# A change to a kernel

A Trainium2 kernel in Tile for eight cores. Each change is traced through the code before it is run; then its result is given, and at the end why.

## The inputs

From the reference program:

~~~python
kernel_name = 'mk_adj_resnorm_d4_adj_r2_63b20f'
~~~

The reference program's inputs, by name, type and shape, before any split over the cores:

~~~text
x: bfloat16 [64, 128, 128]
adj: bfloat16 [64, 128, 128]
L0_gnn_W: bfloat16 [128, 256]
L0_gnn_b: bfloat16 [128]
L1_gnn_W: bfloat16 [128, 128]
L1_gnn_a: bfloat16 [256]
L2_gnn_weight: bfloat16 [128, 128]
L2_gnn_bias: bfloat16 [128]
L3_gnn_W1: bfloat16 [256, 128]
L3_gnn_b1: bfloat16 [128]
L3_gnn_W2: bfloat16 [128, 128]
L3_gnn_b2: bfloat16 [128]
L3_gnn_gamma: bfloat16 [128]
L3_gnn_beta: bfloat16 [128]
~~~

## The kernel

This version passes the check below.

~~~python
from concourse import mybir, bass
from concourse.masks import make_identity
BF = mybir.dt.bfloat16
F32 = mybir.dt.float32
AF = mybir.ActivationFunctionType
ALU = mybir.AluOpType
X = mybir.AxisListType.X
NB = 8
PCH = frozenset(c for c in range(2, 64) if (c % 2 == 0 and c not in (16, 18)) or c % 16 == 13)
FB = 7
NA = 6
EPS = 1e-5
def input_shard_spec():
    s = ("core_a", "core_b", "hbm")
    return {"x": (s, None, None), "adj": (s, None, None)}
def kernel(tc, ins, outs):
    nc = tc.nc
    V, S, G, T = nc.vector, nc.scalar, nc.gpsimd, nc.tensor
    out = outs[0]
    from contextlib import ExitStack
    with ExitStack() as es:
        cp = es.enter_context(tc.tile_pool(name="const", bufs=1))
        wp = es.enter_context(tc.tile_pool(name="work", bufs=2))
        kp = es.enter_context(tc.tile_pool(name="keep", bufs=4))
        bp = es.enter_context(tc.tile_pool(name="mf", bufs=17))
        mp = es.enter_context(tc.tile_pool(name="mt", bufs=4))
        dp = es.enter_context(tc.tile_pool(name="dram", bufs=5, space=bass.MemoryType.DRAM))
        sp = es.enter_context(tc.tile_pool(name="sq", bufs=6))
        yp = es.enter_context(tc.tile_pool(name="yps", bufs=3, space=bass.MemoryType.PSUM))
        ap = es.enter_context(tc.tile_pool(name="aps", bufs=1, space=bass.MemoryType.PSUM))
        pp = es.enter_context(tc.tile_pool(name="pps", bufs=1, space=bass.MemoryType.PSUM))
        E = mybir.EngineType
        es.enter_context(tc.manual_schedule(engines={E.PE, E.Activation, E.DVE, E.Pool}))
        st_ = {"startup": True}
        def psum(shape, dt=F32):
            if st_["startup"]:
                return yp.tile(shape, dt, name="pre", tag="y")
            return pp.tile(shape, dt, name="pre", tag="pre")
        S.preload_act_table_set("natural_log_exp_and_others")
        xs = cp.tile([128, NB, 128], BF, name="xs")
        adj = cp.tile([128, NB, 128], BF, name="adj")
        w0 = cp.tile([128, 256], BF, name="w0")
        b0r = cp.tile([1, 128], BF, name="b0r")
        w1 = cp.tile([128, 129], BF, name="w1")
        a_bc = cp.tile([128, 256], BF, name="a_bc")
        w2 = cp.tile([128, 128], BF, name="w2")
        b2l_bc = cp.tile([128, 128], BF, name="b2l_bc")
        w31 = cp.tile([128, 2, 128], BF, name="w31")
        w32 = cp.tile([128, 128], BF, name="w32")
        b31r = cp.tile([1, 128], BF, name="b31r")
        rows = cp.tile([128, 3, 128], BF, name="rows")
        cols = cp.tile([128, 2], BF, name="cols")
        D = nc.sync.dma_start
        def bc(ap, n):
            return ap.unsqueeze(0).broadcast_to([128, n])
        S.dma_start(out=w0[:], in_=ins["L0_gnn_W"][:, :])
        xT = cp.tile([128, NB, 128], BF, name="xT")
        aT = cp.tile([128, NB, 128], BF, name="aT")
        def loadT(dst, src, lo, hi):
            nc.sync.dma_start_transpose(out=dst[:, lo:hi, :].rearrange("p b n -> p (b n)"), in_=src[lo:hi].rearrange("b n d -> (b n) d"))
        loadT(xT, ins["x"], 0, 2)
        S.dma_start(out=adj[:, 0:2, :], in_=ins["adj"][0:2].rearrange("b n d -> n b d"))
        S.dma_start(out=xs[:, 0:2, :], in_=ins["x"][0:2].rearrange("b n d -> n b d"))
        loadT(aT, ins["adj"], 0, 2)
        D(out=b0r[:], in_=ins["L0_gnn_b"][:].unsqueeze(0))
        D(out=w1[:, 0:128], in_=ins["L1_gnn_W"][:, :])
        D(out=a_bc[:], in_=bc(ins["L1_gnn_a"][:], 256))
        D(out=w2[:], in_=ins["L2_gnn_weight"][:, :])
        D(out=b2l_bc[:], in_=bc(ins["L2_gnn_bias"][:], 128))
        D(out=xs[:, 2:NB, :], in_=ins["x"][2:NB].rearrange("b n d -> n b d"))
        D(out=adj[:, 2:NB, :], in_=ins["adj"][2:NB].rearrange("b n d -> n b d"))
        loadT(xT, ins["x"], 2, NB)
        loadT(aT, ins["adj"], 2, NB)
        D(out=w31[:], in_=ins["L3_gnn_W1"][:, :].rearrange("(t h) k -> h t k", t=2))
        D(out=b31r[:], in_=ins["L3_gnn_b1"][:].unsqueeze(0))
        D(out=w32[:], in_=ins["L3_gnn_W2"][:, :])
        for k, nme in enumerate(["L3_gnn_b2", "L3_gnn_gamma", "L3_gnn_beta"]):
            D(out=rows[:, k, :], in_=bc(ins[nme][:], 128))
        with nc.allow_non_contiguous_dma(reason="bias columns"):
            D(out=cols[:, 0:1], in_=ins["L3_gnn_b1"][:].unsqueeze(1))
            D(out=cols[:, 1:2], in_=ins["L3_gnn_b2"][:].unsqueeze(1))
        ident = cp.tile([128, 128], BF, name="ident")
        make_identity(nc, ident[:])
        ones1 = cp.tile([1, 128], BF, name="ones1")
        V.memset(ones1[:], 1.0)
        onesd = cp.tile([128, 128], BF, name="onesd")
        V.memset(onesd[:], 1.0 / 128)
        sel = cp.tile([128, 128], BF, name="sel")
        V.memset(sel[:], 0.0)
        V.memset(sel[:, 63:64], 1.0 / 128)
        epsc = cp.tile([128, 1], F32, name="epsc")
        V.memset(epsc[:], EPS)
        wab = cp.tile([128, 256], BF, name="wab")
        warep = cp.tile([128, 2, 128], BF, name="warep")
        w2c = cp.tile([128, 128], BF, name="w2c")
        w2g = cp.tile([128, 128], BF, name="w2g")
        b2cg = cp.tile([128, 128], BF, name="b2cg")
        b2col = cp.tile([128, 1], F32, name="b2col")
        b2bf = cp.tile([128, 1], BF, name="b2bf")
        b2sq = cp.tile([128, 120], BF, name="b2sq")
        V.memset(b2sq[:], 0.0)
        w2cT = cp.tile([128, 128], BF, name="w2cT")
        wM = cp.tile([128, 128], BF, name="wM")
        v2 = cp.tile([128, 1], F32, name="v2")
        deg = cp.tile([128, NB], F32, name="deg")
        rdeg = cp.tile([128, NB], F32, name="rdeg")
        dis = cp.tile([128, NB], F32, name="dis")
        def setup_l0():
            p = psum([128, 2, 128], BF)
            T.transpose(p[:, 0, :], w0[:, 0:128], ident[:])
            T.transpose(p[:, 1, :], w0[:, 128:256], ident[:])
            S.copy(wab[:], p[:].rearrange("p a b -> p (a b)"))
        def setup_l1():
            tmpa = cp.tile([128, 2, 128], F32, name="tmpa")
            V.tensor_tensor(tmpa[:], w1[:, 0:128].unsqueeze(1).broadcast_to([128, 2, 128]),
                            a_bc[:].rearrange("p (t o) -> p t o", t=2), ALU.mult)
            wa = cp.tile([128, 2], F32, name="wa")
            V.reduce_sum(wa[:], tmpa[:], axis=X)
            V.tensor_copy(w1[:, 128:129], wa[:, 1:2])
            V.tensor_copy(warep[:], wa[:].unsqueeze(2).broadcast_to([128, 2, 128]))
        def setup_l3():
            mean2 = cp.tile([128, 2], F32, name="mean2")
            V.reduce_sum(mean2[:, 0:1], w32[:], axis=X)
            V.reduce_sum(mean2[:, 1:2], rows[:, 0, :], axis=X)
            V.tensor_scalar(mean2[:], mean2[:], 1.0 / 128, None, ALU.mult)
            V.tensor_scalar(w2c[:], w32[:], mean2[:, 0:1], None, ALU.subtract)
            V.scalar_tensor_tensor(w2g[:], w32[:], mean2[:, 0:1], rows[:, 1, :], ALU.subtract, ALU.mult)
            V.scalar_tensor_tensor(b2cg[:], rows[:, 0, :], mean2[:, 1:2], rows[:, 1, :], ALU.subtract, ALU.mult)
            V.tensor_scalar(b2col[:], cols[:, 1:2], mean2[:, 1:2], None, ALU.subtract)
            V.tensor_copy(b2bf[:], b2col[:])
            V.tensor_tensor(b2sq[:, 56:64], b2col[:].broadcast_to([128, 8]), b2col[:].broadcast_to([128, 8]), ALU.mult)
        def setup_gram():
            p = psum([128, 128], BF)
            T.transpose(p[:], w2c[:], ident[:])
            S.copy(w2cT[:], p[:])
            p = psum([128, 129])
            T.matmul(p[:, 0:128], w2cT[:], w2cT[:], start=True, stop=True)
            T.matmul(p[:, 128:129], w2cT[:], b2bf[:], start=True, stop=True)
            S.copy(wM[:], p[:, 0:128])
            S.mul(v2[:], p[:, 128:129], 2.0)
        def setup_deg(sl):
            n = sl.stop - sl.start
            V.reduce_sum(deg[:, sl], adj[:, sl, :], axis=X)
            V.reciprocal(rdeg[:, sl], deg[:, sl])
        def setup_dis():
            d1 = cp.tile([128, NB], F32, name="d1")
            V.tensor_scalar(d1[:], deg[:], 1.0, None, ALU.add)
            z1 = cp.tile([128, NB], F32, name="z1")
            V.tensor_scalar(z1[:], d1[:], 0.0, None, ALU.is_equal)
            V.tensor_tensor(d1[:], d1[:], z1[:], ALU.add)
            S.activation(d1[:], d1[:], AF.Ln)
            S.activation(d1[:], d1[:], AF.Exp, scale=-0.5)
            V.tensor_scalar(z1[:], z1[:], -1.0, 1.0, ALU.mult, ALU.add)
            V.tensor_tensor(dis[:], d1[:], z1[:], ALU.mult)
        def ln_stats(r):
            st = wp.tile([128, 6], F32, name="st")
            V.bn_stats(st[:], r)
            mv = wp.tile([128, 2], F32, name="mv")
            V.bn_aggr(mv[:], st[:])
            return mv
        def ln_rstd(mv):
            rs = wp.tile([128, 1], F32, name="rs")
            S.activation(rs[:], mv[:, 1:2], AF.Ln, bias=epsc[:, 0:1])
            S.activation(rs[:], rs[:], AF.Exp, scale=-0.5)
            return rs
        def ln_apply(outap, r, mv, rs):
            V.tensor_scalar(outap, r, mv[:, 0:1], rs[:, 0:1], ALU.subtract, ALU.mult)
        def pair_ln_stats(r, mv, nb):
            st = [wp.tile([128, 6], F32, name=f"st{j}") for j in range(nb)]
            for j in range(nb):
                V.bn_stats(st[j][:], r[:, j, :])
            for j in range(nb):
                V.bn_aggr(mv[:, j, :], st[j][:])
        def pair_rstd(mv, nb):
            rs = wp.tile([128, nb], F32, name="rs2", tag=f"rs2_{nb}")
            S.activation(rs[:], mv[:, :, 1], AF.Ln, bias=epsc[:, 0:1])
            S.activation(rs[:], rs[:], AF.Exp, scale=-0.5)
            return rs
        def pair_apply(o, r, mv, rs, nb):
            for j in range(nb):
                V.tensor_scalar(o[:, j, :], r[:, j, :], mv[:, j, 0:1], rs[:, j:j + 1], ALU.subtract, ALU.mult)
        def prelude(b0, nb):
            bs = range(b0, b0 + nb)
            x = xs[:, b0:b0 + nb, :]
            def transposed(a, name):
                aT = wt([128, nb, 128], name, tag="xT")
                if b0 >= 4:
                    nc.sync.dma_start_transpose(out=aT[:], in_=a[:].rearrange("p b d -> p (b d)"))
                    yield "P5"
                    return aT
                yield "P"
                p = psum([128, nb, 128], BF)
                for j in range(nb):
                    T.transpose(p[:, j, :], a[:, j, :], ident[:])
                yield "E"
                S.copy(aT[:], p[:])
                yield "P"
                return aT
            def wt(shape, name, dt=BF, tag=None):
                return wp.tile(shape, dt, name=name, tag=f"{tag or name}_{nb}")
            def kt(shape, name, dt=BF):
                return kp.tile(shape, dt, name=name, tag=f"{name}_{nb}", bufs=3 if nb == 2 else 2)
            p = psum([128, nb, 256])
            for j in range(nb):
                T.matmul(p[:, j, :], xT[:, b0 + j, :], wab[:], start=True, stop=False)
                T.matmul(p[:, j, 0:128], ones1[:], b0r[:], start=False, stop=True)
            yield "E"
            pu = wt([128, nb, 256], "pu")
            V.tensor_copy(pu[:, :, 128:256], p[:, :, 128:256])
            S.copy(pu[:, :, 0:128], p[:, :, 0:128])
            yield "P"
            p = psum([128, nb, 128])
            for j, b in enumerate(bs):
                T.matmul(p[:, j, :], adj[:, b, :], pu[:, j, 128:256], start=True, stop=True)
            yield "E"
            t = wt([128, nb, 128], "t")
            for j, b in enumerate(bs):
                V.scalar_tensor_tensor(t[:, j, :], p[:, j, :], rdeg[:, b:b + 1], pu[:, j, 0:128], ALU.mult, ALU.add)
            r = wt([128, nb, 128], "r")
            V.scalar_tensor_tensor(r[:], t[:], 0.0, x, ALU.max, ALU.add)
            mv = wt([128, nb, 2], "mv2", F32)
            pair_ln_stats(r, mv, nb)
            yield "E"
            rs = pair_rstd(mv, nb)
            yield "E2"
            x1 = wt([128, nb, 128], "x1")
            pair_apply(x1, r, mv, rs, nb)
            x1T = yield from transposed(x1, "x1T")
            p = psum([128, nb, 129])
            for j in range(nb):
                T.matmul(p[:, j, :], x1T[:, j, :], w1[:], start=True, stop=True)
            yield "E"
            sj = wt([128, nb], "sj", F32)
            V.tensor_copy(sj[:], p[:, :, 128])
            hx = wt([128, nb, 129], "hx")
            V.memset(hx[:, :, 128:129], 1.0)
            S.copy(hx[:, :, 0:128], p[:, :, 0:128])
            yield "P"
            p = psum([128, nb, 2, 128])
            for j in range(nb):
                T.matmul(p[:, j, 1, :], warep[:, 1, :], x1T[:, j, :], start=True, stop=True)
                T.matmul(p[:, j, 0, :], warep[:, 0, :], x1T[:, j, :], start=True, stop=True)
            yield "EH"
            sm = wt([128, nb], "sm", F32)
            V.reduce_max(sm[:], p[:, :, 1, :], axis=X)
            s8 = wt([128, 2, nb], "s8", F32)
            V.tensor_scalar(s8[:, 0, :], sm[:], 0.8, None, ALU.mult)
            V.tensor_scalar(s8[:, 1, :], sm[:], -0.8, None, ALU.mult)
            pq = wt([128, 2, nb], "pq", F32)
            V.tensor_tensor(pq[:, 0, :], sj[:], sm[:], ALU.subtract)
            V.tensor_scalar(pq[:, 1, :], pq[:, 0, :], 0.2, None, ALU.mult)
            yield "E"
            AB = wt([128, nb, 2, 128], "AB")
            S.activation(pq[:], pq[:], AF.Exp)
            for j in range(nb):
                S.activation(AB[:, j, 0, :], p[:, j, 0, :], AF.Exp, scale=0.8, bias=s8[:, 0, j:j + 1])
                S.activation(AB[:, j, 1, :], p[:, j, 0, :], AF.Exp, scale=-0.8, bias=s8[:, 1, j:j + 1])
            yield "P"
            p = psum([128, nb, 128])
            for j in range(nb):
                T.matmul(p[:, j, :], aT[:, b0 + j, :], hx[:, j, 0:128], start=True, stop=True)
            yield "E"
            for j in range(nb):
                for h in range(2):
                    V.tensor_scalar(AB[:, j, h, :], AB[:, j, h, :], 1.0, pq[:, h, j:j + 1], ALU.min, ALU.mult)
            ET = wt([128, nb, 128], "ET")
            V.tensor_tensor(ET[:], AB[:, :, 0, :], AB[:, :, 1, :], ALU.max)
            aw = wt([128, nb, 128], "aw")
            (S.copy if nb == 1 else V.tensor_copy)(aw[:], p[:])
            yield "P"
            p = psum([128, nb, 129])
            for j in range(nb):
                T.matmul(p[:, j, :], ET[:, j, :], hx[:, j, :], start=True, stop=True)
            yield "E"
            rd = wt([128, nb], "rd", F32)
            V.reciprocal(rd[:], p[:, :, 128])
            o = wt([128, nb, 128], "o", tag="t")
            for j in range(nb):
                V.scalar_tensor_tensor(o[:, j, :], p[:, j, 0:128], rd[:, j:j + 1], aw[:, j, :], ALU.mult, ALU.add)
            r1 = wt([128, nb, 128], "r1")
            V.scalar_tensor_tensor(r1[:], o[:], 0.2, o[:], ALU.mult, ALU.max)
            r = wt([128, nb, 128], "r")
            V.tensor_tensor(r[:], r1[:], x1[:], ALU.add)
            mv = wt([128, nb, 2], "mv2", F32)
            pair_ln_stats(r, mv, nb)
            yield "E"
            rs = pair_rstd(mv, nb)
            yield "E2"
            x2 = wt([128, nb, 128], "x2")
            pair_apply(x2, r, mv, rs, nb)
            x2T = yield from transposed(x2, "x2T")
            p = psum([128, nb, 128])
            for j in range(nb):
                T.matmul(p[:, j, :], x2T[:, j, :], w2[:], start=True, stop=True)
            yield "E"
            xb = wt([128, nb, 128], "xb")
            V.tensor_tensor(xb[:], x2[:], b2l_bc[:].unsqueeze(1).broadcast_to([128, nb, 128]), ALU.add)
            s = wt([128, nb, 128], "s", tag="ET")
            for j, b in enumerate(bs):
                S.activation(s[:, j, :], p[:, j, :], AF.Copy, scale=dis[:, b:b + 1])
            yield "P"
            p = psum([128, nb, 128])
            for j in range(nb):
                T.matmul(p[:, j, :], aT[:, b0 + j, :], s[:, j, :], start=True, stop=False)
                T.matmul(p[:, j, :], ident[:], s[:, j, :], start=False, stop=True)
            yield "E"
            r = wt([128, nb, 128], "r")
            for j, b in enumerate(bs):
                V.scalar_tensor_tensor(r[:, j, :], p[:, j, :], dis[:, b:b + 1], xb[:, j, :], ALU.mult, ALU.add)
            mv = wt([128, nb, 2], "mv2", F32)
            pair_ln_stats(r, mv, nb)
            yield "E"
            rs = pair_rstd(mv, nb)
            yield "E2"
            x3 = kt([128, nb, 128], "x3")
            pair_apply(x3, r, mv, rs, nb)
            x3T = yield from transposed(x3, "x3T")
            p = psum([128, 2, nb, 128])
            T.matmul(p[:, 0, :, :], w31[:, 0, :], x3T[:], start=True, stop=True)
            T.matmul(p[:, 1, :, :], w31[:, 1, :], x3T[:], start=True, stop=True)
            yield "E"
            hjT = kt([128, nb, 128], "hjT")
            V.tensor_copy(hjT[:], p[:, 1, :, :])
            up = kt([128, nb, 128, 2], "up")
            S.activation(up[:], p[:, 0, :, :].unsqueeze(3).broadcast_to([128, nb, 128, 2]), AF.Identity, bias=cols[:, 0:1])
            for j, b in enumerate(bs):
                st_[b] = dict(x3=x3[:, j, :], aT=aT[:, b0 + j, :], up=up[:, j, :, :], hjT=hjT[:, j, :])
            if FB in bs:
                yield "P"
                ph = psum([128, 2, 128])
                T.matmul(ph[:], x3T[:, FB - b0, :], w31[:], start=True, stop=False)
                T.matmul(ph[:, 0, :], ones1[:], b31r[:], start=False, stop=True)
                yield "E"
                uh = cp.tile([128, 2, 128], BF, name="uh")
                S.copy(uh[:], ph[:])
                ud = dp.tile([128, 128], BF, name="ud")
                D(out=ud[:], in_=uh[:, 0, :])
                nhj = cp.tile([128, 128], BF, name="nhj")
                G.tensor_scalar(nhj[:], uh[:, 1, :], -1.0, None, ALU.mult)
                st_[FB].update(ud=ud, hj=uh[:, 1, :], nhj=nhj)
        mfs = {}
        def mf_load(f):
            q = f % 8
            mf = bp.tile([128, 16, 128], BF, name="mfF", bufs=3) if q < 3 else bp.tile([128, 16, 128], BF, name="mf")
            D(out=mf[:], in_=st_[FB]["ud"][q * 16:(q + 1) * 16, :].unsqueeze(0).broadcast_to([128, 16, 128]))
            mfs[f] = mf
        def f_chunk(f):
            V.tensor_tensor(mfs[f][:], mfs[f][:], st_[FB]["nhj"][:].unsqueeze(1).broadcast_to([128, 16, 128]), ALU.max)
        mts, sqs = {}, {}
        def is_p(c):
            return c in PCH
        def p_chunk(c):
            d = st_[c // 8]
            q = c % 8
            mT = mp.tile([128, 16, 128], BF, name="mTp", bufs=5)
            G.tensor_tensor(
                mT[:], d["hjT"].unsqueeze(1).broadcast_to([128, 16, 128]),
                d["up"][:, q * 16:(q + 1) * 16, 0:1].broadcast_to([128, 16, 128]), ALU.add)
            mts[c] = mT
        def a_add(c, lo=0, hi=16):
            if is_p(c):
                return
            d = st_[c // 8]
            q = c % 8 * 16
            if lo == 0:
                mts[c] = mp.tile([128, 16, 128], BF, name="mT")
            V.tensor_tensor(
                mts[c][:, lo:hi, :].rearrange("p i (j t) -> p i j t", t=2),
                d["hjT"].rearrange("p (j t) -> p j t", t=2).unsqueeze(1).broadcast_to([128, hi - lo, 64, 2]),
                d["up"][:, q + lo:q + hi, :].unsqueeze(2).broadcast_to([128, hi - lo, 64, 2]), ALU.add)
        def a_relu(c, lo=0, hi=16):
            mT = mts[c]
            V.tensor_scalar(mT[:, lo:hi, :], mT[:, lo:hi, :], 0.0, None, ALU.max)
            if c // 8 != FB and hi == 16:
                mf = bp.tile([128, 16, 128], BF, name="mf")
                nc.sync.dma_start_transpose(out=mf[:], in_=mT[:].rearrange("p i j -> p (i j)"))
                mfs[c] = mf
        def is_m(t):
            return t % 16 in (3, 10) and 32 < t < 16 * (NB - 1)
        def b_half(t):
            y = yp.tile([128, 8, 128], F32, name="y", tag="y")
            for k in range(2):
                q = t % 2 * 8 + k * 4
                T.matmul(y[:, k * 4:(k + 1) * 4, :].rearrange("p a b -> p (a b)"), wM[:] if is_m(t) else w2c[:],
                         mts[t // 2][:, q:q + 4, :].rearrange("p a b -> p (a b)"), start=True, stop=True)
            return y
        def sq_half(t, y):
            sqs[t] = sp.tile([128, 8, 128], BF, name="sq")
            S.activation(sqs[t][:], y[:], AF.Square, bias=b2col[:, 0:1])
        def m_dot(t, y):
            sqs[t] = sp.tile([128, 8, 128], BF, name="sqm", bufs=2)
            q = t % 2 * 8
            V.scalar_tensor_tensor(sqs[t][:], y[:], v2[:, 0:1], mts[t // 2][:, q:q + 8, :], ALU.add, ALU.mult)
        vz = ap.tile([128, 2, 2, 128], F32, name="vz")
        dtimes = {}
        for t in range(16 * NB):
            dtimes.setdefault(t + (5 if is_m(t) else 4 if t % 16 == 0 and t < 16 * (NB - 1) else 3), []).append(t)
        dorder = [t for u in sorted(dtimes) for t in dtimes[u]]
        dfirst = {next(t for t in dorder if t // 16 == b) for b in range(NB - 1)}
        dlast = {[t for t in dorder if t // 16 == b][-1] for b in range(NB - 1)}
        dfirst |= set(range(16 * (NB - 1), 16 * NB, 4))
        dlast |= set(range(16 * (NB - 1) + 3, 16 * NB, 4))
        vlast = []
        def var_of(b):
            return vz[:, b % 2, 0, :] if b < NB - 1 else vlast[0][:]
        def d_half(t):
            b, hc = divmod(t, 16)
            var = var_of(b)
            sq = sqs.pop(t)
            W = 64 if b < NB - 1 else 32
            if is_m(t):
                o = hc * 8 // W * W
                T.matmul(var[:, o:o + W], onesd[:], b2sq[:, 56 - hc * 8 + o:56 + W - hc * 8 + o], start=t in dfirst, stop=False)
            for k in range(8):
                i = hc * 8 + k
                o = i // W * W
                T.matmul(var[:, o:o + W], sq[:, k, :], sel[:, 63 - i + o:63 + W - i + o],
                         start=(t in dfirst and k == 0 and not is_m(t)), stop=(t in dlast and k == 7))
        def w_1(b, lo=0, hi=128):
            d = st_[b]
            if lo == 0:
                d["ve"] = wp.tile([128, 128], F32, name="ve")
                d["w"] = kp.tile([128, 128], BF, name="w")
            V.tensor_scalar(d["ve"][:, lo:hi], var_of(b)[:, lo:hi], 0.0, None, ALU.max)
        def w_2(b, lo=0, hi=128):
            d = st_[b]
            ve = d["ve"][:, lo:hi]
            S.activation(ve, ve, AF.Ln, bias=epsc[:, 0:1])
            S.activation(ve, ve, AF.Exp, scale=-0.5)
            V.tensor_tensor(d["w"][:, lo:hi], ve, d["aT"][:, lo:hi], ALU.mult)
        def g_half(b, h, fresh=True):
            d = st_[b]
            w, mf = d["w"], mfs[b * 8 + h // 2]
            z = vz[:, b % 2, 1, :]
            if b == FB:
                T.matmul(z[:, h * 8:(h + 1) * 8], d["hj"], w[:, h * 8:(h + 1) * 8], start=True, stop=False)
            for k in range(8):
                i = h * 8 + k
                T.matmul(z[:, i:i + 1], mf[:, h % 2 * 8 + k, :], w[:, i:i + 1],
                         start=(fresh and b != FB), stop=(fresh and (b != FB or k == 7)))
        xA = cp.tile([128, NA, 128], BF, name="xA")
        xB = cp.tile([128, NB - NA, 128], BF, name="xB")
        evA = cp.tile([128, 8, NA, 128], BF, name="evA")
        evB = [cp.tile([128, 8, 128], BF, name=f"evB{k}") for k in range(NB - NA)]
        outv = out[:, :, :].rearrange("(r b) n d -> n r b d", b=NB)
        def send(k, cc):
            ev, src = (evA[:], xA[:]) if k == 0 else (evB[k - 1][:], xB[:, k - 1, :])
            pat = "R p b f -> S p R b f" if k == 0 else "R p f -> S p R f"
            cc.remote_dma_broadcast_einops(ev, src, remote_sem=cc.sems[k], repeat=pat)
            cc.wait_inc(cc.sems[k], 16, acquire=[ev])
            if k == 0:
                for b in range(NA):
                    D(out=outv[:, :, b, :], in_=evA[:, :, b, :])
            else:
                D(out=outv[:, :, NA + k - 1, :], in_=ev)
        def final(b, cc):
            d = st_[b]
            zT = wp.tile([128, 128], BF, name="zT")
            S.copy(zT[:], vz[:, b % 2, 1, :])
            yield "P"
            p = psum([128, 128])
            T.matmul(p[:], zT[:], w2g[:], start=True, stop=False)
            T.matmul(p[:], d["w"][:], b2cg[:], start=False, stop=False)
            T.matmul(p[:], d["aT"], rows[:, 2, :], start=False, stop=True)
            yield "E"
            r = wp.tile([128, 128], BF, name="rf")
            V.tensor_tensor(r[:], p[:], d["x3"], ALU.add)
            mv = ln_stats(r[:])
            yield "E"
            rs = ln_rstd(mv)
            yield "E"
            ln_apply(xA[:, b, :] if b < NA else xB[:, b - NA, :], r[:], mv, rs)
            if b >= NA:
                send(b - NA + 1, cc[0])
        class Runner:
            total = 0
            def __init__(self, gen, kind, at, fast=False):
                self.gen, self.kind, self.at, self.fast = gen, kind, at, fast
                self.held, self.last = 0, None
            def step(self, kind, t, limit=2):
                if self.kind is None or self.kind[0] != kind or t < self.at:
                    return
                if kind == "P":
                    need = 1
                    if Runner.total + need > limit:
                        return
                    self.held = need
                    Runner.total += need
                was = self.kind
                self.kind = next(self.gen, None)
                if self.kind is None:
                    print("DONE", t, Runner.total)
                if kind == "E" and was != "EH":
                    Runner.total -= self.held
                    self.held = 0
                gaps = {"PP": 1, "PE": 1, "EP": 0} if self.fast else {
                    "PE": 2, "PEH": 2, "EP": 0, "EE": 2, "EHE": 2, "EE2": 2, "E2P": 1, "E2P5": 4}
                self.at = t + gaps.get(f"{was}{self.kind}", 1)
                self.last = kind
        live = [Runner(prelude(0, 1), "P", 0)]
        setup_l0()
        setup_deg(slice(0, 2))
        n = 0
        while live[0].kind is not None:
            for kind in "PE":
                for rn in live:
                    if rn.kind and rn.kind[0] == kind and live[0].kind is not None:
                        rn.step(kind, 10 ** 6, 99)
                        rn.at = 0
            if n == 1:
                live.append(Runner(prelude(1, 1), "P", 0, True))
                setup_l1()
            if n == 4:
                setup_deg(slice(2, NB))
                setup_dis()
            if n == 8:
                setup_l3()
            if n == 11:
                setup_gram()
                live.append(Runner(prelude(2, 2), "P", 0, True))
            n += 1
        print("DONE n", n, Runner.total)
        live = live[1:]
        st_["startup"] = False
        ftime = {}
        for q in range(8):
            ftime.setdefault(92 + q * 4 if q < 3 else 111 + 2 * (q - 3), []).append(8 * FB + q)
        TC = 123
        t7 = 16 * (NB - 1)
        GN = (1, 2, 1, 2, 1, 2, 2, 2, 1, 1, 1, 0, 0, 0, 0, 0)
        GL = {t7 + 14 + k: (2 * k, 2 * k + 1) for k in range(4)}
        GL[t7 + 19] = tuple(range(8, 12))
        GL[t7 + 22] = tuple(range(12, 16))
        WL = {t7 + 12: (0, 64), t7 + 16: (64, 96), t7 + 20: (96, 128)}
        for c in range(6):
            if is_p(c):
                p_chunk(c)
        a_add(0, 0, 8)
        a_add(0, 8, 16)
        a_relu(0, 0, 8)
        a_add(1)
        a_relu(0, 8, 16)
        a_relu(1)
        a_relu(2)
        ys = {0: b_half(0), 1: b_half(1)}
        t = 0
        cc = []
        while t < 16 * NB + 8 or live:
            if t == TC:
                c0 = es.enter_context(tc.collective(replica_groups=[list(range(8))],
                                                    shared_outs=[evA[:]] + [e[:] for e in evB], sems=NB - NA + 1))
                cc.append(c0)
                send(0, c0)
            if t % 2 == 0 and t // 2 + 6 < 64 and is_p(t // 2 + 6):
                p_chunk(t // 2 + 6)
            if t + 6 in ftime:
                mf_load(ftime[t + 6][0])
            if t < 128 and not is_m(t):
                sq_half(t, ys.pop(t))
            b, h = divmod(t - 19, 16)
            if 0 <= b < NB - 1 and h < 2:
                (w_1, w_2)[h](b)
            if t in WL:
                w_1(NB - 1, *WL[t])
            if t - 1 in WL:
                w_2(NB - 1, *WL[t - 1])
            if is_m(t - 1):
                m_dot(t - 1, ys.pop(t - 1))
            for rn in live:
                rn.step("E", t)
            if t // 2 + 3 < 64:
                c = t // 2 + 3
                if t % 2 == 0:
                    a_add(c)
                if t % 2 == (0 if is_p(c) else 1):
                    a_relu(c)
            if t + 2 < 128:
                ys[t + 2] = b_half(t + 2)
            if t == t7:
                vlast.append(yp.tile([128, 128], F32, name="vl", tag="y"))
            b, h = divmod(t - 23, 16)
            if 0 <= b < NB - 1:
                for k in range(sum(GN[:h]), sum(GN[:h + 1])):
                    g_half(b, k, t >= t7 + 3)
            for u in dtimes.get(t, ()):
                d_half(u)
            for h in GL.get(t, ()):
                g_half(NB - 1, h)
            for f in ftime.get(t, ()):
                f_chunk(f)
            if t in (0, 31):
                live.append(Runner(prelude(4 + t // 15, 2), "P", t))
            b, h = divmod(t - 23, 16)
            if (h == 11 and 0 <= b < NB - 1) or t == t7 + 22:
                b = min(b, NB - 1) if t != t7 + 22 else NB - 1
                live.append(Runner(final(b, cc), "E", t + 1))
            for rn in live:
                rn.step("P", t, 1)
            live = [rn for rn in live if rn.kind is not None]
            t += 1
~~~

## The check

Each version is built for the chip and then run in the instruction-level simulator with its race detector on. The run must end, and the outputs must be finite and agree with the reference within bounds. A version can fail by a data race, a semaphore race, a deadlock, NaN or inf, wrong values, a read of memory that it has not written, or a refusal by the build. The simulator fills memory that was never written with NaN and refuses most reads of bytes that still belong to an earlier tile. Tile gives a tile its slot at its first write; tiles of one tag take their slots in the order in which the code first writes them, while other ready work may be reordered; a deadlock over slots is found when the kernel is built. The race detector takes semaphore waits and drains, with what follows from them, as order. Queue order serves between TensorE's matmuls and transposes, except in the row-tile case below; on another engine it does not order a compute instruction's write after an earlier compute instruction's read, whatever the distance. It also counts as data races, when nothing orders them, two engines on one PSUM bank and 32-partition quadrant, reads included; two matmuls from different row tiles of one tiling mode into one bank and quadrant; and two Pool instructions in which different Q7 cores both read or both write the same 16 partitions, the cores being counted from each operand's start partition. A wait on an engine's compute instruction covers its earlier compute instructions. Most reads of SBUF or PSUM bytes last written under another tensor's name are refused, padding included.

## Change 1, to the kernel above

~~~diff
--- before.py
+++ after.py
@@ -363,7 +363,7 @@
             d = st_[c // 8]
             q = c % 8 * 16
             if lo == 0:
-                mts[c] = mp.tile([128, 16, 128], BF, name="mT")
+                mts[c] = mp.tile([128, 16, 128], BF, name="mT", bufs=5)
             V.tensor_tensor(
                 mts[c][:, lo:hi, :].rearrange("p i (j t) -> p i j t", t=2),
                 d["hjT"].rearrange("p (j t) -> p j t", t=2).unsqueeze(1).broadcast_to([128, hi - lo, 64, 2]),
@@ -421,13 +421,13 @@
             if lo == 0:
                 d["ve"] = wp.tile([128, 128], F32, name="ve")
                 d["w"] = kp.tile([128, 128], BF, name="w")
-            V.tensor_scalar(d["ve"][:, lo:hi], var_of(b)[:, lo:hi], 0.0, None, ALU.max)
+            ve = d["ve"][:, lo:hi]
+            S.activation(ve, var_of(b)[:, lo:hi], AF.Relu)
+            S.activation(ve, ve, AF.Ln, bias=epsc[:, 0:1])
+            S.activation(ve, ve, AF.Exp, scale=-0.5)
         def w_2(b, lo=0, hi=128):
             d = st_[b]
-            ve = d["ve"][:, lo:hi]
-            S.activation(ve, ve, AF.Ln, bias=epsc[:, 0:1])
-            S.activation(ve, ve, AF.Exp, scale=-0.5)
-            V.tensor_tensor(d["w"][:, lo:hi], ve, d["aT"][:, lo:hi], ALU.mult)
+            V.tensor_tensor(d["w"][:, lo:hi], d["ve"][:, lo:hi], d["aT"][:, lo:hi], ALU.mult)
         def g_half(b, h, fresh=True):
             d = st_[b]
             w, mf = d["w"], mfs[b * 8 + h // 2]
@@ -527,7 +527,7 @@
             ftime.setdefault(92 + q * 4 if q < 3 else 111 + 2 * (q - 3), []).append(8 * FB + q)
         TC = 123
         t7 = 16 * (NB - 1)
-        GN = (1, 2, 1, 2, 1, 2, 2, 2, 1, 1, 1, 0, 0, 0, 0, 0)
+        GN = (0, 2, 1, 2, 1, 2, 2, 2, 2, 1, 1, 0, 0, 0, 0, 0)
         GL = {t7 + 14 + k: (2 * k, 2 * k + 1) for k in range(4)}
         GL[t7 + 19] = tuple(range(8, 12))
         GL[t7 + 22] = tuple(range(12, 16))
@@ -557,9 +557,11 @@
                 mf_load(ftime[t + 6][0])
             if t < 128 and not is_m(t):
                 sq_half(t, ys.pop(t))
-            b, h = divmod(t - 19, 16)
-            if 0 <= b < NB - 1 and h < 2:
-                (w_1, w_2)[h](b)
+            b, h = divmod(t - 20, 16)
+            if 0 <= b < NB - 1 and h == 0:
+                w_1(b)
+            if 0 <= b < NB - 1 and h == 2:
+                w_2(b)
             if t in WL:
                 w_1(NB - 1, *WL[t])
             if t - 1 in WL:
@@ -593,7 +595,7 @@
             b, h = divmod(t - 23, 16)
             if (h == 11 and 0 <= b < NB - 1) or t == t7 + 22:
                 b = min(b, NB - 1) if t != t7 + 22 else NB - 1
-                live.append(Runner(final(b, cc), "E", t + 1))
+                live.append(Runner(final(b, cc), "E", t + (1 if b == NB - 1 else 3)))
             for rn in live:
                 rn.step("P", t, 1)
             live = [rn for rn in live if rn.kind is not None]
~~~

### Trace

**Step 1. Hunks.**
- a_add: tag `mT` in pool `mt` goes from 4 to 5 slots of 16·128·2 = 4096 B.
- w_1/w_2: the clamp of `var_of(b)` moves from VectorE to a ScalarE Relu; Ln and Exp move into w_1. Touches the `vz` bank, the `vl` slot and `ve`.
- GN: (0,2,1,2,1,2,2,2,2,1,1,…) replaces (1,2,1,2,1,2,2,2,1,1,1,…). Touches z columns and `mf` lifetimes.
- Loop: w_1 moves from t=16b+19 to 16b+20, and w_2 from 16b+20 to 16b+22, for b<7.
- final runner: start becomes t+3 for b<7 and stays t+1 for b=7. Touches `zT`, `pre`, `rf`, `xA`, `xB`.

**Step 2. Space.** Bytes per partition, rounded to 32.
- const: eight-block tiles xs, adj, xT, aT 8192; xA+xB 2048; evA+evB 16384; the loaded weights and rows 3904; the rest (ident to nhj, tmpa included) 5728. Sum 36256.
- work: nb=1 tags 3808, nb=2 tags 7392, others 1184; twice 12384 is 24768.
- keep: 6144 + 2048 + 1024 = 9216.
- mf: 17·4096 + 3·4096 = 81920.
- mt: 5·4096 + 5·4096 = 40960.
- sq: 6·2048 + 2·2048 = 16384.

The total is 209504. The Trainium skill's SBUF page gives about 208 KiB usable, 212992, so 3488 B remain on these figures. The tag `mT` has one call site, so its count is consistent.

**Step 3. Relu on ScalarE.** `S.activation(ve, var_of(b)[:, lo:hi], AF.Relu)` reads fp32 PSUM and writes fp32 SBUF, which ScalarE may do. The skill's ScalarE page lists relu as filler in every table set, so the preloaded set holds it. Ln then adds `epsc`, and Exp scales by -0.5, as before. Is `ve` written before w_2 reads it? Yes: w_1 creates and fills it, and the multiply reads `d["ve"][:, lo:hi]`. Values agree.

**Step 4. Is var complete at w_1?** The last half of block b, 16b+15, has dtime 16b+18, so var is finished before 16b+20. Block b+1 first writes at loop 16b+20 through `d_half`, after w_1 in code order and in the other parity. Both share the vz bank, but Tile inserts the wait between engines on a bank. For b=7 the windows are 124, 128 and 132; halves 119, 123 and 127 are reduced at 122, 126 and 130. All three come earlier.

**Step 5. GN.** The new sum is 0+2+1+2+1+2+2+2+2+1+1 = 16, so every half is issued. The first z matmuls of block b come at 16b+24, after w_2 at 16b+22. They use start=False before t=115 and need clear bits: the `first_mm` of block b+1 at loop 16b+20 clears the bank, and z ends at 16b+33, before the next clear at 16b+36. Block 6 runs at 120 to 129 with fresh true; block 6's var ended at 114 and was read at 116. Nothing is cleared mid-sum.

**Step 6. Does a later g_half leave an `mf` slot held too long?** `mf` of c=8b+k is now released at h = 1,3,4,5,6,7,8,10. The tile 17 later is written at about 16b+2k+28. For k=1 release is at 16b+26 against 16b+30; for k=7 it is 16b+33 against 16b+42. The FB load at t=113 reuses c=43, released at 108. No cycle.

**Step 7. The final runner, by hand.** A final is created when h == 11 in `divmod(t - 23, 16)`. For b=0 that is t=34, for b=5 it is t = 23+80+11 = 114, for b=6 it is 130. The gaps for a non-fast runner are EP 0, PE 2, EE 2.

b=0 starts at 37 and applies at 43 at the earliest; nothing reads xA until the send.

b=5, before the change: at=115, zT copy and matmuls at 115, add and statistics at 117, rstd at 119, apply at 121.

b=5, after the change: `t + (1 if b == NB - 1 else 3)` gives at=117. E at 117 copies zT; EP is 0, so P also runs at 117; PE 2 gives E at 119 (add, `ln_stats`); EE 2 gives 121 (`ln_rstd`); EE 2 gives 123 (`ln_apply(xA[:, b, :]...)`). The psum limit can only make this later.

**Step 8. Who reads xA[:, 5, :], and when?** `TC = 123`, and the loop body opens with `if t == TC:` … `send(0, c0)`. That send passes `xA[:]`, all NA = 6 blocks, to `cc.remote_dma_broadcast_einops`. The step `rn.step("E", t)` comes further down the same iteration. So at t=123 the broadcast is issued in code first, and the write of xA[:, 5, :] follows it. Before the change the apply at 121 came two iterations earlier.

Can Tile repair the order? Its dependencies follow the order of the code: the send is a read, the later apply a write after that read. Tile would hold the apply until the send has read. The only earlier writers of xA are finals 0 to 4, on blocks 0 to 4 (b=4 applies at 107). xA comes from the bufs=1 pool with its own name, and no memset covers block 5. The broadcast therefore reads 256 B per partition that nothing has written, on every schedule.

**Step 9. Remaining places.** final(6): start 133, apply and send(1) at 139. final(7): start 135, `pre` free because final(6) releases at 135, apply and send(2) at 141. `mv`, `rs` and `rf` have two slots for two runners. These sends follow their own apply, so xB is sound.

**Step 10. Weighing.** Space, bits, slots and ScalarE operands hold. The certain fault is the shifted final(5): its apply at t=123 falls behind send(0) in the same iteration. The forecast is a read of never-written xA[:, 5, :] by the broadcast. If the simulator only carries its NaN filler along, the same fault would appear as NaN in the fifth batch of the outputs; the unwritten read is met first.

Verdict before the run: it reads memory that it has not written, or goes out of bounds (chance of passing: 4 in 100).

### Result

The version read memory that it had not written, or went out of bounds.

~~~text
concourse.bass_interp.WorkerFailure: Worker process crashed during simulation: 1 (exit code 1), 2 (exit code 1), 3 (exit code 1), 4 (exit code 1), 5 (exit code 1), 7 (exit code 1), 8 (exit code 1)
Worker 1 raised RuntimeError: Attempt to read data for sbuf tensor xA_193 (id: 40) accessed memory that's partially uninitialized
(The other workers' errors are in this exception's `raised`, and on stderr.)
~~~

## Trying a fix

Step 8 found this fault: the partially uninitialized `xA_193` on worker 1 is `xA`, whose block 5 is applied at t=123, after `send(0, c0)` at `TC = 123`. The repair must return final(5) to `t + 1`; every other shifted start may stay.

~~~diff
--- before.py
+++ after.py
@@ -596,5 +596,5 @@
             if (h == 11 and 0 <= b < NB - 1) or t == t7 + 22:
                 b = min(b, NB - 1) if t != t7 + 22 else NB - 1
-                live.append(Runner(final(b, cc), "E", t + (1 if b == NB - 1 else 3)))
+                live.append(Runner(final(b, cc), "E", t + (1 if b in (NA - 1, NB - 1) else 3)))
             for rn in live:
                 rn.step("P", t, 1)
~~~

final(5) starts at 115, adds at 117, takes rstd at 119 and applies at 121, so all six blocks of `xA` are written before the send at 123. Its z column sums end at 113, so the copy at 115 is complete. Final(4) applies at 107 and the preludes are over, so `pre` is free. No tile or count changes. The remaining risk is a second fault that the stopped run hid, such as in the moved ScalarE work. Chance of passing: 90 in 100.

The patched version passed the check.

The run confirms that moving final(5) alone back to `t + 1` is enough for the check; the patched version was not run on a chip. The patch cures the fault: the write of block 5 again precedes the broadcast in code. It gives up the two-iteration delay for that block only. The try's "must return final(5) to `t + 1`" is too strong: by the printed gaps, a start at `t + 2` would apply at 122, still before the send. Setting `TC` to 124 would also put the apply at 123 first. Neither was run. The passing run does not prove any other hunk alone.

## Why change 1 failed

The deciding rule, that never-written memory may as a rule not be read, comes from the check; Tile's dependencies follow code order, so it adds no wait of the send for a later write. Before the change, the `t + 1` start protected these lines: the apply fell at 121, two iterations before the send. A chip would be harmed too (not run): each core would push stale SBUF bytes as block 5, and `outv[:, :, b, :]` would store them.

The trace in hindsight. The forecast was right, by the right cause. Steps 7 and 8 decided it, and they hold.

Step 2 is false in its work sum. "nb=1 tags 3808, nb=2 tags 7392" leaves out the `rs2_{nb}` tiles: the sums are 3840 and 7424, so "twice 12384 is 24768" becomes twice 12448, 24896. "The total is 209504" should be 209632, and "3488 B remain" 3360. It still fits, and the runs got past the build.

Step 10's "fifth batch of the outputs" is wrong: b=5 counted from 0 is the sixth of each core's eight batches. The result settles its doubt between a refused read and NaN: the read was refused.

Step 4's "Block b+1 first writes at loop 16b+20" and "Both share the vz bank" do not hold for b=6: block 7's first half, 112, has dtime 115, one iteration before w_1(6) at 116, and it writes `vl`, a tile of its own. No harm follows, since block 6's var is not in that tile. The patched version keeps these times and passes.

To carry over. When a change delays a staged producer, step its gaps through to the last write for the latest block and compare that iteration with any hard-coded send time such as `TC`, including which of the two stands first within the same loop body.
